# A change to a kernel

A Trainium2 kernel in Tile for eight cores. Each change is traced through the code before it is run; then its result is given, and at the end why.

## The inputs

From the reference program:

~~~python
kernel_name = 'mk_adj_preln_d2_adj_r2_860890'
~~~

The reference program's inputs, by name, type and shape, before any split over the cores:

~~~text
x: bfloat16 [2048, 256]
adj: bfloat16 [2048, 2048]
L0_gnn_W: bfloat16 [256, 256]
L0_gnn_attn_l: bfloat16 [256, 1]
L0_gnn_attn_r: bfloat16 [256, 1]
L1_gnn_W1: bfloat16 [256, 64]
L1_gnn_W2: bfloat16 [64, 64]
L1_gnn_W3: bfloat16 [256, 64]
L1_gnn_U1: bfloat16 [2, 256, 256]
L1_gnn_U2: bfloat16 [2, 256, 256]
L1_gnn_U3: bfloat16 [2, 256, 256]
L1_gnn_gamma: bfloat16 [256]
L1_gnn_beta: bfloat16 [256]
~~~

## The kernel

This version passes the check below.

~~~python
import math
import numpy as np
import concourse.bass as bass
from concourse import mybir
from concourse.masks import make_identity
AF = mybir.ActivationFunctionType
OP = mybir.AluOpType
AX = mybir.AxisListType
ET = mybir.EngineType
bf = mybir.dt.bfloat16
f32 = mybir.dt.float32
N_BIS = 8
RANGE = math.log(20480.0)
W = 258
def input_shard_spec():
    eight = ("core_a", "core_b", "hbm")
    return {"x": (eight, None), "adj": (eight, None)}
def kernel(tc, ins, outs):
    nc = tc.nc
    V, S, G, T = nc.vector, nc.scalar, nc.gpsimd, nc.tensor
    S.preload_act_table_set("natural_log_exp_and_others")
    with (
        tc.sbuf_pool(name="p", bufs=1) as p,
        tc.sbuf_pool(name="w2", bufs=2) as w2,
        tc.psum_pool(name="pb", bufs=1) as pb,
        tc.psum_pool(name="pa", bufs=2) as pa,
    ):
        def mk(shape, dt, name):
            return p.tile(shape, dt, name=name)
        turn = [0]
        def big(shape, dt=f32):
            u = turn[0]
            turn[0] = (u + 1) % 3
            return pb.tile(shape, dt, name="big%d" % u, offset=4096 * u)
        def single(u):
            return [pb.tile([128, 512], f32, name="f%d%d" % (u, k), offset=4096 * u + 2048 * k) for k in range(2)]
        def sm(shape, dt=f32):
            return pa.tile(shape, dt, name="sm")
        as_, aall = mk([128, 4], f32, "as_"), mk([128, 8, 4], f32, "aall")
        hs, hall = mk([128, 2, W], bf, "hs"), mk([128, 8, 2, W], bf, "hall")
        xs, xall = mk([128, 2, W], bf, "xs"), mk([128, 8, 2, W], bf, "xall")
        xas, xaall = mk([128, 2, W], bf, "xas"), mk([128, 8, 2, W], bf, "xaall")
        ks = [mk([64, 256], bf, "ks%d" % s) for s in range(2)]
        kall = [mk([128, 8, 256], bf, "kall%d" % s) for s in range(2)]
        fbs, fball = mk([128, 2, 512], bf, "fbs"), mk([128, 8, 2, 512], bf, "fball")
        css, csall = mk([128, 16], f32, "css"), mk([128, 16], f32, "csall")
        os_, oall = mk([128, 2, 256], bf, "os_"), mk([128, 8, 2, 256], bf, "oall")
        shared = [t[:] for t in (aall, hall, xall, xaall, csall)] + [fball[:, :, 0], fball[:, :, 1], oall[:, :, 0], oall[:, :, 1]] + [k[0:64] for k in kall]
        with (
            tc.manual_schedule(engines={ET.PE, ET.DVE, ET.Activation, ET.Pool}),
            tc.collective(replica_groups=[list(range(8))], shared_outs=shared, sems=11) as cc,
        ):
            sems = list(cc.sems)
            def gather(dst, src):
                waits.append(send(dst, src))
                wait()
            waits = []
            def wait():
                cc.wait_inc(*waits[0][:2], acquire=[waits[0][2]])
                waits.pop(0)
            def send(dst, src):
                sem = sems.pop(0)
                d = dst.rearrange("p r a b -> p r (a b)") if len(dst.shape) == 4 else dst
                s = src.rearrange("p a b -> p (a b)") if len(src.shape) == 3 else src
                n = cc.remote_dma_broadcast_einops(d, s, remote_sem=sem, repeat="R p f -> S p R f")
                return sem, n, dst
            x = mk([128, 2, 256], bf, "x")
            adj = mk([128, 2, 2048], bf, "adj")
            Ws = mk([128, 2, 256], bf, "Ws")
            alr = mk([128, 2, 2], bf, "alr")
            W1, W3 = mk([128, 2, 64], bf, "W1"), mk([128, 2, 64], bf, "W3")
            Wm2 = mk([64, 64], bf, "Wm2")
            gam, bet = mk([128, 256], bf, "gam"), mk([128, 256], bf, "bet")
            U = [mk([128, 2, 2, 256], bf, "U%d" % k) for k in range(3)]
            ld = nc.sync.dma_start
            ld(out=x[:], in_=ins["x"].rearrange("(t p) d -> p t d", p=128))
            ld(out=Ws[:], in_=ins["L0_gnn_W"].rearrange("(b p) o -> p b o", p=128))
            for k, nm in enumerate(("L0_gnn_attn_l", "L0_gnn_attn_r")):
                ld(out=alr[:, :, k:k + 1], in_=ins[nm].rearrange("(b p) o -> p b o", p=128))
            for t in range(2):
                ld(out=adj[:, t, :], in_=ins["adj"][t * 128:(t + 1) * 128, :])
            ld(out=W1[:], in_=ins["L1_gnn_W1"].rearrange("(b p) o -> p b o", p=128))
            ld(out=Wm2[:], in_=ins["L1_gnn_W2"][:, :])
            ld(out=W3[:], in_=ins["L1_gnn_W3"].rearrange("(b p) o -> p b o", p=128))
            TT = range(2)
            dum = mk([128, 512], bf, "dum")
            V.memset(dum[:], 0.0)
            idf = mk([128, 128], f32, "idf")
            idb = mk([128, 128], bf, "idb")
            idh = mk([128, N_BIS, 128], bf, "idh")
            make_identity(nc, idf[:])
            V.tensor_copy(idb[:], idf[:])
            one = mk([128, 1], bf, "one")
            neg = mk([128, 1], bf, "neg")
            sg = mk([128, 4], bf, "sg")
            kq_ = [mk([128, 4], f32, "kq%d" % k) for k in TT]
            eps = mk([128, 1], f32, "eps")
            mid = mk([128, 1], f32, "mid")
            G.memset(eps[:], 1e-5)
            G.memset(mid[:], -0.5 * RANGE)
            G.memset(one[:], 1.0)
            G.memset(neg[:], -1.0)
            for b in (sg, *kq_, as_):
                G.memset(b[:], 0.0)
            for b in (hs, xs, xas):
                G.memset(b[:, :, 256:258], 1.0)
            qT = [mk([128, 256], bf, "qT%d" % s) for s in range(2)]
            xm1 = mk([128, 2, 256], f32, "xm1")
            G.tensor_scalar(xm1[:], x[:], 1.0, None, OP.subtract)
            G.memset(kall[0][64:128], 0.0)
            G.memset(kall[0][64:65], 1.0)
            for q in qT:
                G.memset(q[64:128], 0.0)
            def warm(k, small=False):
                if k:
                    ps = sm([128, 512]) if small else big([128, 512])
                    for _ in range(k):
                        T.matmul(ps[:], lhsT=dum[:, 0:128], rhs=dum[:], start=True, stop=True)
            fill = []
            post = []
            def slot(k):
                for _ in range(k):
                    if post:
                        post.pop(0)()
                    if fill:
                        fill.pop(0)()
            def flush():
                while fill or post:
                    slot(1)
            WARM = (7, 19, 4, 0, 0, 0, 5, 3)
            warm(WARM[6])
            mv0 = mk([128, 2, 2], f32, "mv0")
            st0 = mk([128, 2, 6], f32, "st0")
            tmp0 = mk([128, 2, 256], f32, "tmp0")
            h0 = mk([128, 2, 256], bf, "h0")
            rs0 = mk([128, 2], f32, "rs0")
            WT = mk([128, 2, 256], bf, "WT")
            Wa = mk([128, 2, 2], bf, "Wa")
            h0T = mk([128, 2, 256], bf, "h0T")
            V.bn_stats(st0[:, 0, :], x[:, 0, :])
            V.bn_stats(st0[:, 1, :], x[:, 1, :])
            V.bn_aggr(mv0[:, 0, :], st0[:, 0, :])
            V.bn_aggr(mv0[:, 1, :], st0[:, 1, :])
            S.activation(rs0[:], mv0[:, :, 1], AF.Ln, bias=eps[:])
            S.activation(rs0[:], rs0[:], AF.Exp, scale=-0.5)
            psw = sm([128, 2, 2, 128], bf)
            for t in range(2):
                for b in range(2):
                    T.transpose(psw[:, b, t, :], Ws[:, t, b * 128:(b + 1) * 128], idb[:])
            warm(WARM[7])
            S.activation(WT[:], psw[:].rearrange("p b t i -> p b (t i)"), AF.Copy)
            for t in range(2):
                V.tensor_scalar(tmp0[:, t, :], x[:, t, :], mv0[:, t, 0:1], 0.0, OP.subtract, OP.max)
            pw = sm([128, 2, 2])
            for b in range(2):
                for o in range(2):
                    T.matmul(pw[:, b, :], lhsT=WT[:, o, b * 128:(b + 1) * 128], rhs=alr[:, o, :], start=o == 0, stop=o == 1)
            S.activation(Wa[:], pw[:], AF.Copy)
            ph0 = sm([128, 2, 2, 128], bf)
            for t in range(2):
                V.tensor_scalar(h0[:, t, :], tmp0[:, t, :], rs0[:, t:t + 1], None, OP.mult)
                for b in range(2):
                    T.transpose(ph0[:, b, t, :], h0[:, t, b * 128:(b + 1) * 128], idb[:])
            V.tensor_copy(h0T[:], ph0[:].rearrange("p b t i -> p b (t i)"))
            pab = big([128, 2, 512])
            pa2 = sm([128, 2])
            ph = big([128, 2, 512])
            for b in range(2):
                T.matmul(pab[:, 1, 0:256], lhsT=Wa[:, b, 1:2].to_broadcast([128, 128]), rhs=h0T[:, b, :], start=b == 0, stop=b == 1)
            for t in range(2):
                for b in range(2):
                    T.matmul(pa2[:, t:t + 1], lhsT=h0T[:, b, t * 128:(t + 1) * 128], rhs=Wa[:, b, 1:2], start=b == 0, stop=b == 1)
            V.tensor_reduce(as_[:, 2:3], pab[:, 1, 0:256], AX.X, OP.max)
            V.tensor_copy(as_[:, 0:2], pa2[:])
            waits.append(send(aall[:], as_[:]))
            for t in range(2):
                for b in range(2):
                    T.matmul(ph[:, t, 0:256], lhsT=h0T[:, b, t * 128:(t + 1) * 128], rhs=Ws[:, b, :], start=b == 0, stop=b == 1)
            V.tensor_copy(hs[:, 0, 0:256], ph[:, 0, 0:256])
            S.activation(hs[:, 1, 0:256], ph[:, 1, 0:256], AF.Copy)
            waits.append(send(hall[:], hs[:]))
            for k in range(3):
                G.dma_start(out=U[k][:], in_=ins["L1_gnn_U%d" % (k + 1)].rearrange("s (b p) o -> p s b o", p=128))
            G.dma_start(out=gam[:], in_=ins["L1_gnn_gamma"][:].partition_broadcast(128))
            G.dma_start(out=bet[:], in_=ins["L1_gnn_beta"][:].partition_broadcast(128))
            wait()
            for b in range(2):
                T.matmul(pab[:, 0, 0:256], lhsT=Wa[:, b, 0:1].to_broadcast([128, 128]), rhs=h0T[:, b, :], start=b == 0, stop=b == 1)
            a1b = mk([128, 256], f32, "a1b")
            S.activation(a1b[:], pab[:, 0, 0:256], AF.Copy)
            adjT = mk([128, 16, 256], bf, "adjT")
            psT = [None, None]
            def adjtr(g, t):
                if t == 0:
                    psT[g] = big([128, 8, 256], bf)
                for k in range(8):
                    j = 8 * g + k
                    T.transpose(psT[g][:, k, t * 128:(t + 1) * 128], adj[:, t, j * 128:(j + 1) * 128], idb[:])
            adjtr(0, 0)
            adjtr(0, 1)
            def adjev(q, eng):
                src = psT[q // 2][:, 4 * (q % 2):4 * (q % 2) + 4, :]
                if eng is V:
                    V.tensor_copy(adjT[:, 4 * q:4 * q + 4, :], src)
                else:
                    S.activation(adjT[:, 4 * q:4 * q + 4, :], src, AF.Copy)
            W1T = mk([64, 2, 128], bf, "W1T")
            W12 = mk([128, 2, 64], bf, "W12")
            psq = sm([64, 2, 128], bf)
            for b in range(2):
                T.transpose(psq[:, b, :], W1[:, b, :], idb[:])
            adjev(0, S)
            S.activation(W1T[:], psq[:], AF.Copy)
            a2x = mk([128, 1], f32, "a2x")
            bj = mk([128, 8, 2], f32, "bj")
            sp = mk([128, 256], f32, "sp")
            rj, F2 = mk([128, 16], f32, "rj"), mk([128, 16], f32, "F2")
            E2 = mk([128, 256], bf, "E2")
            V.tensor_reduce(a2x[:], aall[:, :, 2], AX.X, OP.max)
            V.tensor_scalar(sp[:], a1b[:], a2x[:], 0.0, OP.add, OP.max)
            V.tensor_scalar(bj[:], aall[:, :, 0:2], a2x[:], None, OP.subtract)
            S.activation(E2[:], sp[:], AF.Exp, scale=-0.8)
            bjf = bj[:].rearrange("p a b -> p (a b)")
            S.activation(rj[:], bjf, AF.Exp, scale=0.8)
            S.activation(F2[:], bjf, AF.Exp, scale=0.2)
            t13 = mk([128, 4, 256], bf, "t13")
            for j in (14, 15):
                G.tensor_scalar(t13[:, j - 12, :], E2[:], rj[:, j:j + 1], F2[:, j:j + 1], OP.max, OP.mult)
            wait()
            adjev(1, S)
            adjtr(1, 0)
            adjtr(1, 1)
            warm(WARM[0])
            pwq = sm([128, 2, 64])
            for b in range(2):
                T.matmul(pwq[:, b, :], lhsT=W1T[:, b, :], rhs=Wm2[:], start=True, stop=True)
            pcs = sm([128, 16])
            for j in range(16):
                for t in range(2):
                    T.matmul(pcs[:, j:j + 1], lhsT=adj[:, t, j * 128:(j + 1) * 128], rhs=one[:], start=t == 0, stop=t == 1)
            adjev(2, S)
            adjev(3, S)
            S.activation(W12[:], pwq[:], AF.Copy)
            S.activation(css[:], pcs[:], AF.Copy)
            mu = [mk([128, 16, 2, 66], bf, "mu%d" % t) for t in TT]
            sem = sems.pop(0)
            n = cc.remote_dma_broadcast_einops(csall[:], css[:], remote_sem=sem, rearrange="R p (S f) -> S p (R f)")
            cc.wait_inc(sem, n, acquire=[csall[:]])
            for n in range(N_BIS):
                G.tensor_scalar(idh[:, n, :], idf[:], 2.0 ** -(n + 2), None, OP.mult)
            for b in mu:
                G.memset(b[:, :, :, 64:66], 1.0)
            G.memset(kall[1][64:128], 0.0)
            G.memset(kall[1][64:65], 1.0)
            po = [sm([128, 257]) for t in range(2)]
            t4 = mk([128, 16, 256], bf, "t4")
            t1 = [None] * 4
            def l0a(g):
                if g == 3:
                    t1[g] = t13
                else:
                    t1[g] = w2.tile([128, 4, 256], bf, name="t1")
                for k in range(4 if g < 3 else 2):
                    j = 4 * g + k
                    V.tensor_scalar(t1[g][:, k, :], E2[:], rj[:, j:j + 1], F2[:, j:j + 1], OP.max, OP.mult)
            def l0b(g, a, b):
                V.tensor_tensor(t4[:, 4 * g + a:4 * g + b, :], t1[g][:, a:b, :], adjT[:, 4 * g + a:4 * g + b, :], OP.mult)
            l0a(0)
            for g in range(4):
                if g < 3:
                    l0a(g + 1)
                js = range(4 * g, 4 * g + 4)
                if g < 3:
                    l0b(g, 0, 4)
                    order = [(j, t) for j in js for t in TT]
                else:
                    l0b(g, 0, 2)
                    l0b(g, 2, 4)
                    order = [(j, t) for t in TT for j in js]
                for j, t in order:
                    T.matmul(po[t][:], lhsT=t4[:, j, t * 128:(t + 1) * 128], rhs=hall[:, j // 2, j % 2, 0:257], start=j == 0, stop=j == 15)
            prs = sm([128, 2])
            for t in TT:
                for j in range(16):
                    T.matmul(prs[:, t:t + 1], lhsT=adjT[:, j, t * 128:(t + 1) * 128], rhs=one[:], start=j == 0, stop=j == 15)
            warm(WARM[1])
            x1 = mk([128, 2, 256], f32, "x1")
            rd = mk([128, 2], f32, "rd")
            mv1 = mk([128, 2, 2], f32, "mv1")
            st1 = mk([128, 2, 6], f32, "st1")
            rs1 = mk([128, 2], f32, "rs1")
            xT = mk([128, 2, 256], bf, "xT")
            ez = mk([128, 2, 256], f32, "ez")
            rl = mk([128, 2, 256], f32, "rl")
            for t in TT:
                V.tensor_scalar(rd[:, t:t + 1], po[t][:, 256:257], 1e-9, None, OP.add)
            V.reciprocal(rd[:], rd[:])
            for t in TT:
                S.activation(ez[:, t, :], po[t][:, 0:256], AF.Exp, scale=rd[:, t:t + 1])
            V.scalar_tensor_tensor(rl[:, 1, :], po[1][:, 0:256], rd[:, 1:2], xm1[:, 1, :], OP.mult, OP.add)
            S.activation(rl[:, 0, :], po[0][:, 0:256], AF.Relu, scale=rd[:, 0:1])
            V.scalar_tensor_tensor(ez[:, 0, :], ez[:, 0, :], 1.0, xm1[:, 0, :], OP.min, OP.add)
            V.tensor_tensor(rl[:, 1, :], rl[:, 1, :], xm1[:, 1, :], OP.max)
            V.tensor_tensor(x1[:, 0, :], ez[:, 0, :], rl[:, 0, :], OP.add)
            V.bn_stats(st1[:, 0, :], x1[:, 0, :])
            V.scalar_tensor_tensor(x1[:, 1, :], ez[:, 1, :], 1.0, rl[:, 1, :], OP.min, OP.add)
            V.bn_aggr(mv1[:, 0, :], st1[:, 0, :])
            V.bn_stats(st1[:, 1, :], x1[:, 1, :])
            V.bn_aggr(mv1[:, 1, :], st1[:, 1, :])
            for t in TT:
                S.activation(rs1[:, t:t + 1], mv1[:, t, 1:2], AF.Ln, bias=eps[:])
                S.activation(rs1[:, t:t + 1], rs1[:, t:t + 1], AF.Exp, scale=-0.5)
            for t in TT:
                V.tensor_scalar(ez[:, t, :], x1[:, t, :], mv1[:, t, 0:1], 0.0, OP.subtract, OP.max)
                V.tensor_scalar(xs[:, t, 0:256], ez[:, t, :], rs1[:, t:t + 1], None, OP.mult)
            def xtr(src, dst, t):
                ps = big([128, 2, 128], bf)
                for b in range(2):
                    T.transpose(ps[:, b, :], src[:, t, b * 128:(b + 1) * 128], idb[:])
                if t:
                    V.tensor_copy(dst[:, :, t * 128:(t + 1) * 128], ps[:])
                else:
                    S.activation(dst[:, :, t * 128:(t + 1) * 128], ps[:], AF.Copy)
            def kproj(s, xt, t, pk):
                for b in range(2):
                    T.matmul(pk[:, t, 0:128], lhsT=W3[:, b, :], rhs=xt[:, b, t * 128:(t + 1) * 128], start=b == 0, stop=b == 1)
            def kev(s, t, pk):
                if t:
                    V.tensor_copy(ks[s][:, 128:256], pk[:, 1, 0:128])
                else:
                    S.activation(ks[s][:, 0:128], pk[:, 0, 0:128], AF.Copy)
            def qproj(s, xt):
                pq = big([64, 256])
                for b in range(2):
                    T.matmul(pq[:], lhsT=W12[:, b, :], rhs=xt[:, b, :], start=b == 0, stop=b == 1)
                S.activation(qT[s][0:64], pq[:], AF.Copy)
            pk = big([64, 2, 512])
            xtr(xs, xT, 0)
            warm(2, True)
            xtr(xs, xT, 1)
            kproj(0, xT, 0, pk)
            kev(0, 0, pk)
            warm(2, True)
            kproj(0, xT, 1, pk)
            kev(0, 1, pk)
            qproj(0, xT)
            warm(WARM[2])
            waits.append(send(kall[0][0:64], ks[0][:]))
            waits.append(send(xall[:], xs[:]))
            wait()
            wait()
            rc = mk([128, 2, 2], f32, "rc")
            cs = mk([128, 2], f32, "cs")
            V.tensor_reduce(cs[:], csall[:].rearrange("p (r f) -> p f r", r=8), AX.X, OP.add)
            for t in TT:
                V.tensor_scalar(rc[:, t, 0:1], prs[:, t:t + 1], 1.0, 1e-12, OP.add, OP.max)
                V.tensor_scalar(rc[:, t, 1:2], cs[:, t:t + 1], 1.0, 1e-12, OP.add, OP.max)
            V.reciprocal(rc[:], rc[:])
            x1b = mk([128, 2, 256], f32, "x1b")
            G.tensor_tensor(x1b[:], x1[:], bet[:, None, :].to_broadcast([128, 2, 256]), OP.add)
            eT = mk([128, 2, 16, 128], bf, "eT")
            lg = mk([128, 2, 1024], bf, "lg")
            fm = [mk([128, 16, 128], bf, "mf%d" % t) for t in TT]
            me = [mk([128, 16, 128], bf, "me%d" % t) for t in TT]
            def attend(s, xx, early, finish):
                nm = "a%d" % s
                q = qT[s]
                kf = kall[s][:].rearrange("p r i -> p (r i)")
                nmx = mk([128, 2], bf, nm + "nmx")
                mx = mk([128, 2, 2], f32, nm + "mx")
                nc9 = mk([128, 2], f32, nm + "nc9")
                F = mk([128, 4], f32, nm + "F")
                turn[0] = 0
                def row(t, c):
                    ps = big([128, 1024])
                    for h in range(2):
                        T.matmul(ps[:, h * 512:(h + 1) * 512], lhsT=q[:, t * 128:(t + 1) * 128], rhs=kf[:, c * 1024 + h * 512:c * 1024 + (h + 1) * 512], start=True, stop=True)
                    return ps
                def fold(o):
                    for a, b in ((lg[:, 0, 0:512], lg[:, 0, 512:1024]), (lg[:, 1, 0:512], lg[:, 1, 512:1024]), (lg[:, 0, 0:512], lg[:, 1, 0:512])):
                        V.tensor_tensor(a, a, b, OP.max)
                    V.tensor_reduce(o, lg[:, 0, 0:512], AX.X, OP.max, negate=True)
                def ev(c, ps):
                    S.activation(lg[:, c, :], ps[:], AF.Copy)
                def negmax():
                    V.tensor_scalar(nmx[:, 0:1], mx[:, 0, 0:1], mx[:, 0, 1:2], -1.0, OP.max, OP.mult)
                def bcmax(t):
                    ps = sm([128, 128])
                    T.matmul(ps[:], lhsT=nmx[:, t:t + 1].to_broadcast([128, 128]), rhs=idb[:], start=True, stop=True)
                    return ps
                def expT(t, c):
                    ps = big([128, 8, 128])
                    for k in range(8):
                        j = 8 * c + k
                        T.matmul(ps[:, k, :], lhsT=kf[:, j * 128:(j + 1) * 128], rhs=q[:, t * 128:(t + 1) * 128], start=True, stop=True)
                    S.activation(eT[:, t, 8 * c:8 * c + 8, :], ps[:], AF.Exp)
                ps00, ps01, ps10 = row(0, 0), row(0, 1), row(1, 0)
                V.tensor_reduce(mx[:, 0, 0:1], ps00[:], AX.X, OP.max)
                ev(0, ps10)
                ps11 = row(1, 1)
                V.tensor_reduce(mx[:, 0, 1:2], ps01[:], AX.X, OP.max)
                ev(1, ps11)
                negmax()
                warm(WARM[3 + s], True)
                slot(FILL0[0])
                pn = bcmax(0)
                S.activation(q[64:65, 0:128], pn[64:65, :], AF.Copy)
                expT(0, 0)
                expT(0, 1)
                fold(nmx[:, 1:2])
                slot(FILL0[1])
                pn = bcmax(1)
                slot(FILL0[2])
                def uni(t, c):
                    V.tensor_scalar(mu[t][:, 8 * c:8 * c + 8, :, 0:64], eT[:, t, 8 * c:8 * c + 8, :].rearrange("p j (h i) -> p j h i", h=2), math.exp(-0.5 * RANGE), None, OP.is_ge)
                def sl(h):
                    return slice(64 * h, 64 * h + 64)
                def fmm(t, h, m, w):
                    for j in range(16):
                        T.matmul(dg[2 * t + h][:, 0:w], lhsT=eT[:, t, j, :], rhs=m[:, j, 0:w], start=j == 0, stop=j == 15)
                def uf(t):
                    for h in TT:
                        fmm(t, h, mu[t][:, :, h, :], 65)
                V.tensor_copy(q[64:65, 128:256], pn[64:65, :])
                uni(0, 0)
                uni(0, 1)
                expT(1, 0)
                expT(1, 1)
                (f0, f1), (k0, k1), (f2, f3) = single(2), single(0), single(1)
                dg = [f0, f1, f2, f3]
                kb = [k0, k1]
                slot(FILL0[3])
                uf(0)
                slot(FILL0[4])
                tbs = [None] * 4
                tbf = [None] * 2
                pend = []
                def upd(i, n):
                    t, h = i // 2, i % 2
                    if n == 1 and h == 0:
                        V.tensor_scalar(nc9[:, t:t + 1], dg[i][:, 64:65], -0.9, None, OP.mult)
                    junk = w2.tile([128, 64], f32, name="junk")
                    V.tensor_tensor_reduce(junk[sl(h)], dg[i][sl(h), 0:64], idf[sl(h), sl(h)], 1.0, 0.0, OP.mult, OP.add, F[sl(h), i:i + 1])
                    ident = idh[:, n - 1, sl(h)]
                    o = kb[h][:, t * 64:t * 64 + 64]
                    if n > 1:
                        lk = kq_[(n - 1) % 2][:, i:i + 1].bitcast(bf)[:, 1:2]
                        T.matmul(o, lhsT=lk.to_broadcast([128, 128]), rhs=idb[:, sl(h)], start=True, stop=False)
                    if n == N_BIS:
                        T.matmul(o, lhsT=neg[:].to_broadcast([128, 128]), rhs=ident, start=False, stop=False)
                    S.activation(sg[sl(h), i:i + 1], F[sl(h), i:i + 1], AF.Sign, bias=nc9[sl(h), t:t + 1])
                    drain()
                    T.matmul(o, lhsT=sg[:, i:i + 1].to_broadcast([128, 128]), rhs=ident, start=n == 1, stop=True)
                    if n < N_BIS:
                        tbs[i] = w2.tile([128, 64], bf, name="tb%d" % i)
                        d = tbs[i][:]
                    else:
                        if h == 0:
                            tbf[t] = w2.tile([128, 128], bf, name="tbf%d" % t)
                        d = tbf[t][:, sl(h)]
                    def tail():
                        S.activation(d, o, AF.Exp, scale=RANGE, bias=mid[:])
                        if n < N_BIS:
                            k = kq_[n % 2]
                            S.activation(k[sl(h), i:i + 1], sg[sl(h), i:i + 1], AF.Identity, scale=2.0 ** -(n + 1), bias=kq_[1 - n % 2][sl(h), i:i + 1] if n > 1 else 0.0)
                    pend.append(tail)
                def drain():
                    while pend:
                        pend.pop(0)()
                def mask(i, n):
                    t, h = i // 2, i % 2
                    m = w2.tile([128, 16, 64], bf, name="m%d" % i)
                    V.tensor_tensor(m[:], eT[:, t, :, sl(h)], tbs[i][:, None, :].to_broadcast([128, 16, 64]), OP.is_ge)
                    fmm(t, h, m, 64)
                upd(0, 1)
                uni(1, 0)
                upd(1, 1)
                drain()
                uni(1, 1)
                uf(1)
                for n in range(2, N_BIS + 1):
                    if s == 0 and n == 5:
                        flush()
                        wait()
                        wait()
                        step2_fills()
                    mask(0, n)
                    if n == 2:
                        upd(2, 1)
                    upd(3, n - 1)
                    slot(FILL(n, 0))
                    mask(1, n)
                    upd(0, n)
                    slot(FILL(n, 1))
                    mask(2, n)
                    upd(1, n)
                    slot(FILL(n, 2))
                    mask(3, n)
                    upd(2, n)
                    slot(FILL(n, 3))
                ap = [None, None]
                def fmask(t, a, b):
                    V.tensor_tensor(fm[t][:, a:b, :], eT[:, t, a:b, :], tbf[t][:, None, :].to_broadcast([128, b - a, 128]), OP.is_ge)
                def fmul(t, a, b, eng=V):
                    eng.tensor_tensor(me[t][:, a:b, :], fm[t][:, a:b, :], eT[:, t, a:b, :], OP.mult)
                def fagg(t, a, b, last=False):
                    if a == 0:
                        ap[t] = big([128, 257])
                    for j in range(a, b):
                        T.matmul(ap[t][:], lhsT=me[t][:, j, :], rhs=xx[:, j // 2, j % 2, 0:257], start=j == 0, stop=last and j == b - 1)
                fmask(0, 0, 8)
                upd(3, N_BIS)
                drain()
                slot(2) if s == 0 else flush()
                fmul(0, 0, 8)
                fagg(0, 0, 8)
                fmask(0, 8, 16)
                fmul(0, 13, 16, G)
                slot(1)
                fmul(0, 8, 13)
                fagg(0, 8, 13)
                fagg(0, 13, 16, True)
                fmask(1, 8, 16)
                fmul(1, 12, 16, G)
                fmask(1, 0, 8)
                slot(1)
                early(ap, 0)
                fmul(1, 0, 8)
                fagg(1, 0, 8)
                early(ap, 1)
                early(ap, 2)
                fmul(1, 8, 12)
                fagg(1, 12, 16)
                fagg(1, 8, 12, True)
                early(ap, 3)
                finish(ap)
            ZA = mk([128, 2, 256], f32, "ZA")
            ee = mk([128, 2, 512], f32, "ee")
            xfT = mk([128, 2, 256], bf, "xfT")
            st = {}
            def smooth0(b, j):
                if j == 0:
                    st["ps"] = sm([128, 256])
                ps = st["ps"]
                if j < 16:
                    T.matmul(ps[:], lhsT=xall[:, j // 2, j % 2, b * 128:(b + 1) * 128], rhs=adjT[:, j, :], start=j == 0, stop=False)
                else:
                    T.matmul(ps[:], lhsT=idb[:], rhs=xT[:, b, :], start=False, stop=True)
                    post.append(lambda: S.activation(xfT[:, b, :], ps[:], AF.Copy))
            def uprod(t):
                ps = sm([128, 512])
                for k in TT:
                    for b in TT:
                        T.matmul(ps[:, k * 256:(k + 1) * 256], lhsT=xfT[:, b, t * 128:(t + 1) * 128], rhs=U[k][:, 1, b, :], start=b == 0, stop=b == 1)
                def ev(k):
                    S.activation(fbs[:, t, k * 256:(k + 1) * 256], ps[:, k * 256:(k + 1) * 256], AF.Copy, scale=rc[:, t, k:k + 1])
                    if k:
                        waits.append(send(fball[:, :, t], fbs[:, t]))
                for k in TT:
                    post.append(lambda k=k: ev(k))
            def smooth1(t, j):
                if j == 0:
                    st["ps"] = sm([128, 512])
                ps = st["ps"]
                if j < 16:
                    u, r = j // 8, j % 8
                    T.matmul(ps[:], lhsT=adjT[:, 2 * r + u, t * 128:(t + 1) * 128], rhs=fball[:, r, u, :], start=j == 0, stop=False)
                elif j < 18:
                    for b in TT:
                        k = j - 16
                        T.matmul(ps[:, k * 256:(k + 1) * 256], lhsT=xfT[:, b, t * 128:(t + 1) * 128], rhs=U[k][:, 0, b, :], start=False, stop=False)
                else:
                    T.matmul(ps[:], lhsT=idb[:], rhs=fbs[:, t, :], start=False, stop=True)
                    def ev(k):
                        c = slice(k * 256, (k + 1) * 256)
                        S.activation(ee[:, t, c], ps[:, c], AF.Copy, scale=rc[:, t, k:k + 1])
                        if k:
                            G.tensor_tensor(ee[:, t, 0:256], ee[:, t, 0:256], ee[:, t, c], OP.add)
                    for k in TT:
                        post.append(lambda k=k: ev(k))
            def zadd(t):
                G.tensor_tensor(ZA[:, t, :], ZA[:, t, :], ee[:, t, 0:256], OP.add)
            def skip():
                pass
            def z0(t):
                ps = sm([128, 256])
                T.matmul(ps[:], lhsT=idb[:], rhs=xs[:, t, 0:256], start=True, stop=False)
                for b in TT:
                    T.matmul(ps[:], lhsT=xaT[:, b, t * 128:(t + 1) * 128], rhs=U[2][:, 0, b, :], start=False, stop=b == 1)
                post.append(lambda: S.activation(ZA[:, t, :], ps[:], AF.Copy))
            def vstep(t):
                ps = big([128, 256])
                for b in range(2):
                    T.matmul(ps[:], lhsT=xaT[:, b, t * 128:(t + 1) * 128], rhs=U[2][:, 1, b, :], start=b == 0, stop=b == 1)
                S.activation(xas[:, t, 0:256], ps[:], AF.Copy)
            rr = mk([128, 2], f32, "rr")
            xaT = mk([128, 2, 256], bf, "xaT")
            dgr = mk([128, 2, 128], bf, "dgr")
            def xnorm(ap, t, then=None):
                V.reciprocal(rr[:, t:t + 1], ap[t][:, 256:257])
                S.activation(xas[:, t, 0:256], ap[t][:, 0:256], AF.Copy)
                if then:
                    then()
                V.tensor_scalar(dgr[:, t, :], idb[:], rr[:, t:t + 1], None, OP.mult)
                ps = big([128, 2, 128])
                for b in range(2):
                    T.matmul(ps[:, b, :], lhsT=xas[:, t, b * 128:(b + 1) * 128], rhs=dgr[:, t, :], start=True, stop=True)
                if t:
                    V.tensor_copy(xaT[:, :, 128:256], ps[:])
                else:
                    S.activation(xaT[:, :, 0:128], ps[:], AF.Copy)
            def early0(ap, k):
                if k == 1:
                    xnorm(ap, 0)
            GAP = (2, 2, 0, 0)
            def finish0(ap):
                pk = big([64, 2, 512])
                kproj(1, xaT, 0, pk)
                slot(GAP[0])
                xnorm(ap, 1, lambda: kev(1, 0, pk))
                slot(GAP[1])
                kproj(1, xaT, 1, pk)
                kev(1, 1, pk)
                qproj(1, xaT)
            FILL, FILL0 = lambda n, k: 2 if n < 4 else 1, (8, 3, 4, 4, 4)
            fill.extend(lambda b=b, j=j: smooth0(b, j) for b in TT for j in range(17))
            fill.append(skip)
            fill.extend(lambda t=t: uprod(t) for t in TT)
            fill.append(skip)
            def step2_fills():
                fill.extend(lambda t=t, j=j: smooth1(t, j) for t in TT for j in range(19))
                fill.extend([skip, skip])
                fill.extend(lambda t=t: zadd(t) for t in TT)
            attend(0, xall, early0, finish0)
            waits.append(send(kall[1][0:64], ks[1][:]))
            for t in TT:
                vstep(t)
            waits.append(send(xaall[:], xas[:]))
            fill[:0] = [lambda t=t: z0(t) for t in TT]
            wait()
            wait()
            slot(GAP[3])
            FILL, FILL0 = lambda n, k: 1, (4, 2, 1, 2, 2)
            mv = mk([128, 2, 2], f32, "mv2")
            stt = mk([128, 2, 6], f32, "st2")
            rs = mk([128, 2], f32, "rs2")
            def zstat(ap, t, k):
                if k == 0:
                    V.reciprocal(rr[:, t:t + 1], ap[t][:, 256:257])
                if k == 1:
                    V.scalar_tensor_tensor(ZA[:, t, :], ap[t][:, 0:256], rr[:, t:t + 1], ZA[:, t, :], OP.mult, OP.add)
                if k == 2:
                    V.bn_stats(stt[:, t, :], ZA[:, t, :])
                if k == 3:
                    V.bn_aggr(mv[:, t, :], stt[:, t, :])
                    S.activation(rs[:, t:t + 1], mv[:, t, 1:2], AF.Ln, bias=eps[:])
                    S.activation(rs[:, t:t + 1], rs[:, t:t + 1], AF.Exp, scale=-0.5)
            def fin(t):
                V.scalar_tensor_tensor(ez[:, t, :], ZA[:, t, :], mv[:, t, 0:1], gam[:], OP.subtract, OP.mult)
                V.scalar_tensor_tensor(os_[:, t, :], ez[:, t, :], rs[:, t:t + 1], x1b[:, t, :], OP.mult, OP.add)
            def early1(ap, k):
                zstat(ap, 0, k)
                if k == 3:
                    fin(0)
                    waits.append(send(oall[:, :, 0], os_[:, 0]))
            def finish1(ap):
                for k in range(4):
                    zstat(ap, 1, k)
                fin(1)
            attend(1, xaall, early1, finish1)
            waits.append(send(oall[:, :, 1], os_[:, 1]))
            wait()
            wait()
        ov = outs[0].rearrange("(r t p) d -> p r t d", p=128, t=2)
        for t, eng in enumerate((nc.sync, nc.scalar)):
            eng.dma_start(out=ov[:, :, t], in_=oall[:, :, t])
~~~

## The check

Each version is built for the chip and then run in the instruction-level simulator with its race detector on. The run must end, and the outputs must be finite and agree with the reference within bounds. A version can fail by a data race, a semaphore race, a deadlock, NaN or inf, wrong values, a read of memory that it has not written, or a refusal by the build. The simulator fills memory that was never written with NaN and refuses most reads of bytes that still belong to an earlier tile. Tile gives a tile its slot at its first write; tiles of one tag take their slots in the order in which the code first writes them, while other ready work may be reordered; a deadlock over slots is found when the kernel is built.

## Change 1, to the kernel above

~~~diff
--- before.py
+++ after.py
@@ -511,19 +511,18 @@
                 fmask(0, 0, 8)
                 upd(3, N_BIS)
                 drain()
-                slot(2) if s == 0 else flush()
+                if s:
+                    flush()
                 fmul(0, 0, 8)
                 fagg(0, 0, 8)
                 fmask(0, 8, 16)
                 fmul(0, 13, 16, G)
-                slot(1)
                 fmul(0, 8, 13)
                 fagg(0, 8, 13)
                 fagg(0, 13, 16, True)
                 fmask(1, 8, 16)
                 fmul(1, 12, 16, G)
                 fmask(1, 0, 8)
-                slot(1)
                 early(ap, 0)
                 fmul(1, 0, 8)
                 fagg(1, 0, 8)
@@ -547,17 +546,17 @@
                 else:
                     T.matmul(ps[:], lhsT=idb[:], rhs=xT[:, b, :], start=False, stop=True)
                     post.append(lambda: S.activation(xfT[:, b, :], ps[:], AF.Copy))
-            def uprod(t):
-                ps = sm([128, 512])
-                for k in TT:
-                    for b in TT:
-                        T.matmul(ps[:, k * 256:(k + 1) * 256], lhsT=xfT[:, b, t * 128:(t + 1) * 128], rhs=U[k][:, 1, b, :], start=b == 0, stop=b == 1)
-                def ev(k):
+            def uprod(t, k):
+                if k == 0:
+                    st["ps"] = sm([128, 512])
+                ps = st["ps"]
+                for b in TT:
+                    T.matmul(ps[:, k * 256:(k + 1) * 256], lhsT=xfT[:, b, t * 128:(t + 1) * 128], rhs=U[k][:, 1, b, :], start=b == 0, stop=b == 1)
+                def ev():
                     S.activation(fbs[:, t, k * 256:(k + 1) * 256], ps[:, k * 256:(k + 1) * 256], AF.Copy, scale=rc[:, t, k:k + 1])
                     if k:
                         waits.append(send(fball[:, :, t], fbs[:, t]))
-                for k in TT:
-                    post.append(lambda k=k: ev(k))
+                post.append(ev)
             def smooth1(t, j):
                 if j == 0:
                     st["ps"] = sm([128, 512])
@@ -612,7 +611,7 @@
             def early0(ap, k):
                 if k == 1:
                     xnorm(ap, 0)
-            GAP = (2, 2, 0, 0)
+            GAP = (1, 2, 0, 0)
             def finish0(ap):
                 pk = big([64, 2, 512])
                 kproj(1, xaT, 0, pk)
@@ -622,11 +621,10 @@
                 kproj(1, xaT, 1, pk)
                 kev(1, 1, pk)
                 qproj(1, xaT)
-            FILL, FILL0 = lambda n, k: 2 if n < 4 else 1, (8, 3, 4, 4, 4)
+            FILL, FILL0 = lambda n, k: 2 if n < 3 or n == 3 and k < 3 else 1, (7, 3, 4, 4, 4)
             fill.extend(lambda b=b, j=j: smooth0(b, j) for b in TT for j in range(17))
             fill.append(skip)
-            fill.extend(lambda t=t: uprod(t) for t in TT)
-            fill.append(skip)
+            fill.extend(lambda t=t, k=k: uprod(t, k) for t in TT for k in TT)
             def step2_fills():
                 fill.extend(lambda t=t, j=j: smooth1(t, j) for t in TT for j in range(19))
                 fill.extend([skip, skip])
@@ -636,11 +634,11 @@
             for t in TT:
                 vstep(t)
             waits.append(send(xaall[:], xas[:]))
-            fill[:0] = [lambda t=t: z0(t) for t in TT]
+            fill[-4:-2] = [lambda t=t: z0(t) for t in TT] + [skip]
             wait()
             wait()
             slot(GAP[3])
-            FILL, FILL0 = lambda n, k: 1, (4, 2, 1, 2, 2)
+            FILL, FILL0 = lambda n, k: 1, (3, 2, 2, 2, 2)
             mv = mk([128, 2, 2], f32, "mv2")
             stt = mk([128, 2, 6], f32, "st2")
             rs = mk([128, 2], f32, "rs2")
@@ -669,8 +667,7 @@
                 fin(1)
             attend(1, xaall, early1, finish1)
             waits.append(send(oall[:, :, 1], os_[:, 1]))
-            wait()
-            wait()
-        ov = outs[0].rearrange("(r t p) d -> p r t d", p=128, t=2)
-        for t, eng in enumerate((nc.sync, nc.scalar)):
-            eng.dma_start(out=ov[:, :, t], in_=oall[:, :, t])
+            ov = outs[0].rearrange("(r t p) d -> p r t d", p=128, t=2)
+            for t, eng in enumerate((nc.sync, nc.scalar)):
+                wait()
+                eng.dma_start(out=ov[:, :, t], in_=oall[:, :, t])
~~~

### Trace

1. Hunks in order.
- Attend tail: `slot(2)` for s = 0 and two `slot(1)` calls go; `flush()` stays for s = 1.
- `uprod` is split into `uprod(t, k)`, sharing one "sm" tile through `st["ps"]`. It touches `fbs`, `fball` and two remote semaphores.
- `GAP[0]` goes from 2 to 1.
- s = 0: `FILL` changes at n = 3, k = 3, and `FILL0[0]` from 8 to 7. The fill list has four uprod entries and loses the trailing skip.
- `z0` moves from the front to `fill[-4:-2]`, with one skip.
- s = 1: `FILL0` becomes (3,2,2,2,2).
- Output: each `wait()` and its store of `oall[:, :, t]` move inside the collective block.

2. Fill count for s = 0. Entries: 2·17 smooth0 = 34, skip = 35, uprod(0,0), (0,1), (1,0), (1,1) = 36 to 39. Slots before n = 5: `FILL0` 7+3+4+4+4 = 22; n = 2 gives 8 (30); n = 3 gives 2+2+2+1 = 7 (37); n = 4 gives 4 (41). All 39 entries run, and slot 40 pops the last post. `flush()` at n = 5 would drain any remainder before the two `wait()` calls.

3. Is `xfT` written before uprod reads it? `slot` pops a post before a fill. Entry 17 (b = 0, j = 16) posts the copy, run at slot 18. Entry 34 posts the b = 1 copy, run at slot 35 before the skip. Entry 36 is the first reader, so both halves come earlier in program order, and Tile tracks the dependency from ACT to PE.

4. Do the split uprod closures name the right tile? `ps = st["ps"]` is a local of each call, as are `t` and `k`, and `ev` closes over them. Slot 36: allocation, k = 0 matmuls, post. Slot 37: ev(0,0) reads columns 0:256, then (0,1) writes 256:512. Slot 38: ev(0,1) scales and sends `fball[:, :, 0]`, then (1,0) sets a new `st["ps"]`. Slot 39: ev(1,0), (1,1). Slot 40: ev(1,1) sends half 1. No smooth0 or smooth1 call falls between k = 0 and k = 1 to replace `st["ps"]`.

5. Could the second half's `start=b == 0` damage the first? The tile is 512 fp32, one 2 KiB bank. The Trainium skill's PSUM page says a first matmul clears written bits over the whole bank, not data. Group k = 0 has already stopped, so nothing of it accumulates later. ACT reading while PE writes the same bank would collide, but ev(0,0) precedes the (0,1) matmuls in program order on the same tile, and Tile serializes same-bank pairs of two engines within a tensor. That places a semaphore between them.

6. Sends and semaphores. Order: aall, hall, css, kall0, xall, fball0, fball1, kall1, xaall, oall0, oall1 = 11, matching `sems=11`. `waits` is empty before fball0, so the two waits at n = 5 pop fball0 then fball1. Each semaphore serves one transfer.

7. Remaining slots in s = 0. After `step2_fills`: 38 smooth1 + 2 skips + 2 zadd = 42. n = 5 to 8 gives 16 slots. The tail has none now, and finish0 gives 1 + 2. Total 19, which is exactly smooth1(0, 0..18). Two evs for t = 0 stay in `post`; 23 fills remain: 19 smooth1(1), skip, skip, zadd(0), zadd(1).

8. The slice `fill[-4:-2]` is exactly the two skips. The result is 19 smooth1(1), z0(0), z0(1), skip, zadd(0), zadd(1): 24 entries. Had the consumption differed the end would be the same, since only the front is popped.

9. Pool "sm" has 2 slots; are three ever live in s = 1? Slot 1 pops ev(0, k=0), then smooth1(1,0) opens a second tile while ev k = 1 is pending: two live. Slot 2 pops that ev and the old tile dies. `FILL0[0]` = 3 covers both before `bcmax(0)`, leaving smooth1(1) plus pn: two. The ACT copy of pn row 64 comes before `bcmax(1)`, which then takes the freed slot. The second pn is read by `V.tensor_copy(q[64:65, 128:256]...` after `slot(2)`, with only smooth1(1) open. `FILL0` totals 11, so j = 0..10.

10. The end of the list in s = 1. n = 2 reaches 15, n = 3 reaches 19 (j = 18), which posts ev0 and ev1. Slot 20: ev0, then z0(0) allocates; smooth1(1) and z0(0) are live. Slot 21: ev1 frees smooth1(1), then z0(1) allocates; two live. Slot 22: ZA0 copy, then skip. Slot 23: ZA1 copy, then zadd(0). Slot 24 (n = 5, first): zadd(1). No pn remains open here, so no slot cycle appears.

11. Do the zadds read written data? ZA0 is written at slot 22, ZA1 at 23. `ee[:, 0]` gets its copies at slots 1 and 2 and its Pool add there; `ee[:, 1]` at slots 20 and 21. zstat first uses ZA in the tail of attend 1, well after slot 24. This holds.

12. s = 0 slot liveness: smooth0 b = 0 opens in `slot(7)`, pn0 and then pn1 take the other slot in turn (items at 7, 10, 14), and pn1 is read before item 18 opens the b = 1 tile. At 36 and 38 the predecessor's final read was just popped. `z0` moved later still reads `xaT`, `xs` and `U[2]`; nothing in attend 1 rewrites them, as `early1` and `finish1` never call xnorm.

13. Output. `waits` holds [oall0, oall1]: `early1` at k = 3 sends the first, the second follows attend 1. The loop waits on oall0 with `acquire=[dst]`, issues the SP store of half 0, waits on oall1, then issues the ACT store of half 1. Each store reads only the half just acquired. Could the store escape the collective's exit? The read is a tracked access of a shared tile, the same kind as PE reading `hall` inside the block. HWDGE from SP or ACT is legal for a plain store, and `ld` already issues SP DMAs in this block. How the block's exit treats pending DMA reads is not printed; oall is written only once per core, so no later writer of it shows.

14. Forecast: no fault found. The riskiest new access is `z0(1)`'s "sm" tile, closed by `post.pop(0)()` running ev1 before `fill.pop(0)()`. The stores inside the collective are the remaining uncertainty, closed by `wait()` directly before each `eng.dma_start`. A pass is expected.

Verdict before the run: it passes the check (chance of passing: 88 in 100).

### Result

The version passed the check.

## Why change 1 passed

A near version failed with a semaphore race:

~~~text
concourse.bass_interp.WorkerRaceCondition: Worker process crashed during simulation: 5 (exit code 1), 6 (exit code 1), 7 (exit code 1), 8 (exit code 1)
Worker 5 raised bass_rust.SemaphoreRace: Pool (I-4641) clears semaphore 110:collective_9_88 from 2 to 0 but is not ordered after these increments of it, which may then land after it:
core 4 (I-2638) (incremented it to 2)
(The other workers' errors are in this exception's `raised`, and on stderr.)
~~~

From that version to this one:

~~~diff
--- before.py
+++ after.py
@@ -668,2 +668,6 @@
             attend(1, xaall, early1, finish1)
             waits.append(send(oall[:, :, 1], os_[:, 1]))
+            ov = outs[0].rearrange("(r t p) d -> p r t d", p=128, t=2)
+            for t, eng in enumerate((nc.sync, nc.scalar)):
+                wait()
+                eng.dma_start(out=ov[:, :, t], in_=oall[:, :, t])
~~~

The place most likely to break is the end of the collective block, where `send(oall[:, :, 0], os_[:, 0])` and the `oall[:, :, 1]` send must land before their semaphores are cleared. The line that keeps it right is `wait()` inside the store loop. It calls `cc.wait_inc`, which by default executes nothing. It announces the count and makes later accesses of the acquired buffer, here each `eng.dma_start`, wait for it. At the end of a Tile kernel every announced count is waited for.

The near version has both sends but neither `wait()` nor store. Nothing there announces the last two counts, so nothing orders the peers' increments before the clear. The message shows the missing order on worker 5, which is core 4: Pool "clears semaphore 110:collective_9_88 from 2 to 0", unordered after core 4's own increment. `sems.pop(0)` counted from 0 gives 9 to the first `oall` send, so that is the likely semaphore; the message does not name the send. The near version also never stores the output, which the run did not reach.

The earlier passing kernel announced both counts with two `wait()` calls inside the block; moving the loop inside keeps that. The deciding rule, that each pushed count must be ordered before the clear, here by being announced, comes from the message and from how `wait_inc` works.

On a chip. No chip run of this version is shown, and a pass in the simulator leaves that open.

The trace in hindsight. The forecast was right. Steps 6 and 13 came closest: 11 sends for `sems=11`, and a `wait()` before each store. No step considered the clearing of the semaphores, the risk the near version exposes, so the reasons close it only partly.

Step 13 is false in "issues the SP store of half 0, waits on oall1": `wait_inc` holds no engine; it declares a count, and each store waits through `acquire`. Step 1 is false in saying that each `wait()` moves inside the collective block: both calls were already inside it, and only the stores move in.

The recounts stand: 39 fills with slot 40 taking the last post, 19 slots used of 42, then 24 entries ending at slot 24.

Step 13 left the block's exit with pending reads as not printed; the pass settles that for the simulator only.

To carry over. When the final waits and output stores of a collective are moved or dropped, check that every send's count is still announced with `wait_inc`, so that the peers' increments are ordered before the semaphore is cleared.
